# A change to a kernel

A Trainium2 kernel in raw Bass. Each change is traced through the code before it is run; then its result is given, and at the end why.

## The inputs

From the reference program:

~~~python
kernel_name = 'mk_decoder_postln_d1_seqx_r4_3c1b0a'
~~~

The reference program's inputs, by name, type and shape:

~~~text
x: float32 [16, 256, 256]
ctx_1024: float32 [16, 256, 256]
L0_attn_Wq: float32 [256, 256]
L0_attn_bq: float32 [256]
L0_attn_Wk: float32 [256, 256]
L0_attn_bk: float32 [256]
L0_attn_Wv: float32 [256, 256]
L0_attn_bv: float32 [256]
L0_attn_Wo: float32 [256, 256]
L0_attn_bo: float32 [256]
L0_xattn_in_proj_w: float32 [768, 256]
L0_xattn_in_proj_b: float32 [768]
L0_xattn_out_proj_w: float32 [256, 256]
L0_xattn_out_proj_b: float32 [256]
L0_ffn_router_weight: float32 [32, 256]
L0_ffn_router_bias: float32 [32]
L0_ffn_gate_w: float32 [32, 128, 256]
L0_ffn_up_w: float32 [32, 128, 256]
L0_ffn_down_w: float32 [32, 256, 128]
L0_ffn_shared_gate_w: float32 [256, 256]
L0_ffn_shared_up_w: float32 [256, 256]
L0_ffn_shared_down_w: float32 [256, 256]
~~~

## The kernel

This version passes the check below. Parts that the changes do not touch are left out, as marked.

~~~python
import numpy as np
import concourse.bass as bass
from concourse import mybir
from contextlib import ExitStack
P = 128
D = 256
DK = D // P
S = 256
T = S // P
H, HD = 16, 16
CH = 64
NP = H // 2
E, EI = 32, 128
GRP, GE = 4, E // 4
TOPK, TOPG = 4, 2
SH = 256
ROUTE_SCALE = 2.5
LN_EPS = 1e-5
BIG = 1e30
RW = D + 2
UNROLL = 8
ROWS = 16
YS = 4
FT = 2
STEPS = 12
VW = 2 * 2 * HD
SEMAPHORES = (
    "a_gb", "a_hg", "a_k", "a_norm", "a_num", "a_pTa", "a_pTb", "a_pr", "a_prT", "a_q", "a_sc", "a_sha", "a_shb",
    "a_tanh", "a_v", "a_vo", "a_x1", "a_x1T", "a_x2", "a_x2T", "a_xbT", "a_yb", "a_z", "g_frs", "g_iota", "g_pow1",
    "g_pow2", "g_row", "g_rs1", "g_rs2", "g_xc", "g_xc2", "ld_base", "ld_cT", "ld_const", "ld_qk", "ld_vo", "ld_w",
# ... lines 31 to 39 stand in the diff
    n = nseq * S
    blocks = (n * TOPK + E * (P - 1)) // P
    return n, P + n, blocks
def constants(nseq):
    n, region, blocks = shapes(nseq)
    p = np.arange(P)
    table = -(-blocks // UNROLL) * UNROLL
    parts = [
        np.eye(P),
        (p[:, None] < p[None, :]),
        np.ones((P, P)),
        (p[:, None] // HD % 2 == np.arange(2)[None]),
        np.concatenate([((np.arange(38)[None] - 6) % 8 // 2 == 0) & (p[:, None] // CH == (a + np.arange(38)[None]) % 2)
                        for a in range(2)], axis=1),
        np.concatenate([p[:, None] == 32 * q + np.arange(P)[None] // HD for q in range(4)], axis=1),
        np.tile(np.arange(E) * region + P + 1.0, (P, 1)),
        (p[:, None] <= np.arange(E)[None]),
        np.tile(np.arange(table), (P, 1)),
        p[:, None],
        n * TOPK + np.arange(blocks)[None, :] * P + p[:, None],
    ]
    at, out = 0, {}
    for name, a in zip(("ident", "before", "ones", "headmask", "denmask", "spread", "region", "upto", "blockno", "part", "nowhere"), parts):
        out[name] = (at, a.shape[1])
        at += a.shape[1]
    return out, np.concatenate([a.astype(np.float32) for a in parts], axis=1)
def build(nc, d, out):
    F32, I32 = mybir.dt.float32, mybir.dt.int32
    ALU, ACT, AX = mybir.AluOpType, mybir.ActivationFunctionType, mybir.AxisListType
    nseq = d["x"].shape[0]
    N, REGION, BLOCKS = shapes(nseq)
    CC, _ = constants(nseq)
    TABLE = CC["blockno"][1]
    TILES = N // P
    routed = nc.dram_tensor("routed", (E * REGION, RW), F32).ap()
    y = nc.dram_tensor("y", (TOPK * N + BLOCKS * P, D), F32).ap()
    base = nc.dram_tensor("base", (N, D), F32).ap()
    ctx = ExitStack()
    with ctx:
        def sb(name, shape, dt=F32):
            return ctx.enter_context(nc.sbuf_tensor(f"{name}_tile", shape, dt))
        def sem(name):
            return ctx.enter_context(nc.semaphore(name))
        banks = ctx.enter_context(nc.psum_tensor("banks", [P, 8, 512], F32))
        bank = [banks[:, b, :] for b in range(8)]
# ... lines 85 to 97 left out
        w_flat = w_expert[:, :, :].rearrange("p e n -> p (e n)")
        w_attn = w_flat[:, E * 3 * D - DK * 4 * D:].rearrange("p (k j n) -> p k j n", k=DK, j=4)
        bo_rows = w_flat[0:1, DK * 3 * P:DK * 3 * P + 2 * D].rearrange("p (j n) -> p j n", j=2)
        rep = w_flat[:, 0:DK * 3 * P].rearrange("p (k j n) -> p k j n", k=DK, j=3)
# ... lines 102 to 157 left out
        ve2 = [sa(f"ve2{u}", [P, T]) for u in range(2)]
        rs2 = sa("rs2", [P, T])
        x2 = [sa(f"x2{u}", [P, T, D]) for u in range(2)]
        x2T = sa("x2T", [P, DK, S])
        hs = sa("hs", [P, DK, S])
        acc_sb = sa("acc_sb", [P, T, D])
        row = sa("row", [P, TOPK, T, RW])
        sc = sa("sc", [P, T, E])
        sfc = sa("sfc", [P, T, E])
        g8 = sa("g8", [P, T, GRP, 8])
        gs = sa("gs", [P, T, GRP + 6])
        gm = sa("gm", [P, T, 8])
        gv = sa("gv", [P, T, 8])
        gr = sa("gr", [P, T, GRP + 6])
        gsel = sa("gsel", [P, T, GRP])
        tmp = sa("tmp", [P, T, E + 4])
        em = sa("em", [P, T, 8])
        ev = sa("ev", [P, T, 8])
        er = sa("er", [P, T, E + 4])
        msel = sa("msel", [P, T, E])
        wsum = sa("wsum", [P, T])
        wraw = sa("wraw", [P, T, E])
        mine = sa("mine", [P, T, TOPK, E])
        key = sa("key", [P, T, E])
        slot = sa("slot", [P, T, 8])
        idx = sa("idx", [P, T, TOPK], I32)
        ctx_a.close()
        past = sb("past", [E, TABLE])
        tab = sb("tab", [1, 4, TABLE])
        tab_i = sb("tab_i", [1, 2, TABLE], I32)
        onehot = sb("onehot", [E, TABLE])
        away = sb("away", [P, BLOCKS], I32)
# ... lines 190 to 198 stand in the diff
        base_sb = sb("base_sb", [P, TILES, D])
        f4 = [w_flat[:, u * TOPK * FT * D:(u + 1) * TOPK * FT * D].rearrange("p (k t d) -> p k t d", k=TOPK, t=FT)
              for u in range(STEPS)]
        fst = [sb(f"fst{u}", [P, FT, 6]) for u in range(STEPS)]
        fag = [sb(f"fag{u}", [P, FT, 2]) for u in range(STEPS)]
        fve = [sb(f"fve{u}", [P, FT]) for u in range(STEPS)]
        frs = [sb(f"frs{u}", [P, FT]) for u in range(STEPS)]
        fnmr = [sb(f"fnmr{u}", [P, FT]) for u in range(STEPS)]
        SEM = {name: sem(name) for name in SEMAPHORES}
        def after(e, semaphore, value):
            if value > 0:
                e.wait_ge(semaphore, value)
        class Own:
            def __init__(self, e, name):
                self.e, self.name, self.n = e, name, 0
            def __call__(self, ins):
                self.n += 1
                ins.then_inc(SEM[self.name], 1)
                self.e.wait_ge(SEM[self.name], self.n)
        def number(turn, u):
            return turn * UNROLL + u
        def values(engine, row, n):
            _, v = nc.values_load_multi_w_load_instructions(
                tab_i[0:1, row, n:n + UNROLL], engines=[engine], min_val=0, max_val=(E * REGION - P, (E - 1) * 3 * D)[row],
                skip_runtime_bounds_check_because="the table is clamped to the experts and their regions for any counts")
            return {n + u: v[u] for u in range(UNROLL)}
        blk = ctx.enter_context(nc.Block())
        def live(i):
            return 0 <= i < nseq
        def transpose(e, o, i):
            return e.transpose(o, i, ident)
        def pe_setup(e):
# ... lines 231 to 241 left out
            e.wait_ge(SEM["v_rep"], 1)
# ... lines 243 to 258 left out
        def pe_z(e, i):
            e.wait_ge(SEM["ld_xT"], 16 * (i + 1))
            after(e, SEM["a_pTb"], i - 1)
            after(e, SEM["v_key"], i - 3)
            after(e, SEM["v_mx"], i)
# ... lines 264 to 268 left out
        def pe_vo(e, i):
# ... lines 270 to 273 left out
            after(e, SEM["v_o"], i - 1)
# ... lines 275 to 295 left out
        def pe_av1(e, i):
            e.wait_ge(SEM["a_prT"], i + 1)
            e.wait_ge(SEM["a_vo"], i + 1)
            after(e, SEM["v_shb"], i)
# ... lines 300 to 304 left out
        def pe_x1T(e, i):
            e.wait_ge(SEM["a_x1"], i + 1)
            after(e, SEM["v_ve1"], min(i + 1, nseq))
# ... lines 308 to 311 left out
        def pe_k(e, i):
            e.wait_ge(SEM["ld_cT"], 16 * (i + 1))
            after(e, SEM["v_shb"], i)
# ... lines 315 to 339 left out
        def pe_scores2(e, i):
# ... lines 341 to 345 left out
            after(e, SEM["v_hs"], i - 2)
# ... lines 347 to 356 left out
        def pe_pTa(e, i):
            e.wait_ge(SEM["a_sha"], i + 1)
            after(e, SEM["v_shb"], min(i + 1, nseq))
# ... lines 360 to 364 left out
        def pe_pTb(e, i):
# ... lines 366 to 368 left out
            after(e, SEM["v_key"], i - 2)
            after(e, SEM["v_mx"], min(i + 2, nseq))
# ... lines 371 to 403 left out
        def pe_spread(e, i):
            e.wait_ge(SEM["v_rden"], i + 1)
            after(e, SEM["v_rden"], min(i + 1, nseq))
# ... lines 407 to 414 left out
        def pe_out2(e, i):
            e.wait_ge(SEM["v_o"], i + 1)
            after(e, SEM["v_h1"], i - 1)
            after(e, SEM["v_ve2"], i)
# ... lines 419 to 423 left out
        def pe_x2T(e, i):
            e.wait_ge(SEM["a_x2"], i + 1)
            after(e, SEM["a_sc"], i)
            after(e, SEM["v_o"], min(i + 2, nseq))
# ... lines 428 to 441 left out
        def pe_gate(e, i):
            e.wait_ge(SEM["a_x2T"], i + 1)
            e.wait_ge(SEM["ld_w"], 16 * 3)
            after(e, SEM["v_h1"], i)
            after(e, SEM["v_ve2"], min(i + 2, nseq))
# ... lines 447 to 451 left out
        def pe_up(e, i):
# ... lines 453 to 455 left out
            after(e, SEM["v_hs"], i)
# ... lines 457 to 461 left out
        def pe_shared_out(e, i):
            e.wait_ge(SEM["v_hs"], i + 1)
            after(e, SEM["a_num"], min(i + 3, nseq))
            after(e, SEM["a_q"], min(i + 4, nseq))
            after(e, SEM["a_vo"], min(i + 5, nseq))
            after(e, SEM["v_acc"], i)
            for t in range(T):
                for k in range(DK):
                    m = e.matmul(bank[0][:, t * D:(t + 1) * D], hs[:, k, t * P:(t + 1) * P], w_shared_out[:, k, :],
                                 start=k == 0, stop=k == DK - 1)
            m.then_inc(SEM["p_shout"], 1)
        def pe_rank(e, i):
            e.wait_ge(SEM["v_msel"], i + 1)
            after(e, SEM["a_pTb"], min(i + 3, nseq))
            after(e, SEM["v_key"], i)
            f = lambda a: a[:, :, :].rearrange("p t x -> p (t x)")
            e.matmul(bank[1][:, 0:T * E], c("before"), f(msel), start=True, stop=False)
            m = e.matmul(bank[1][:, 0:T * E], c("ones"), f(macc), start=False, stop=True)
            m.then_inc(SEM["p_rank"], 1)
        def pe_tables(e):
            e.wait_ge(SEM["v_key"], nseq)
            e.wait_ge(SEM["v_acc"], nseq)
            e.matmul(bank[7][0:E, 0:1], macc[:, 0, :], c("ones")[:, 0:1], start=True, stop=True)\
                .then_inc(SEM["p_tab"], 1)
            e.wait_ge(SEM["v_nblk"], 1)
            e.matmul(bank[7][0:E, 1:2], c("upto", E), nblk[:, :], start=True, stop=True).then_inc(SEM["p_tab"], 1)
            e.wait_ge(SEM["v_onehot"], 1)
            e.matmul(bank[5][0:1, 0:TABLE], counts[:, :], onehot[:, :], start=True, stop=True)
            e.matmul(bank[6][0:1, 0:TABLE], c("ones", E)[:, 0:1], past[:, :], start=True, stop=True)
            e.matmul(bank[6][0:1, TABLE:2 * TABLE], nblk[:, :], past[:, :], start=True, stop=True)\
                .then_inc(SEM["p_tab"], 1)
            e.wait_ge(SEM["v_adr"], 1)
            e.matmul(bank[5][:, 0:BLOCKS], c("ones", 1), tab[:, 3, 0:BLOCKS], start=True, stop=True)\
                .then_inc(SEM["p_tab"], 1)
# ... lines 496 to 510 stand in the diff
                                 xbT[u % 2][:, k * P:(k + 1) * P], start=k == 0, stop=k == DK - 1)
            m.then_inc(SEM["p_gu"], 1)
# ... lines 513 to 520 stand in the diff
            return a.rearrange("p t d -> p (t d)")
        def part(g, k):
            return flat(f4[g % STEPS][:, k, 0:OUTS[g][1], :])
        def base_rows(g):
            j, n = OUTS[g]
            return flat(base_sb[:, j:j + n, :])
        def sum_rows(g):
            return bank[g % 8][:, 0:OUTS[g][1] * D]
        def sync_out(e):
            for a in range(YS):
                e.wait_ge(SEM[f"st_y{a}"], 16 * ((BLOCKS - 1 - a) // YS + 1))
            for g, (j, n) in enumerate(OUTS):
                u = g % STEPS
                after(e, SEM[f"st_out{u}"], 16 * (g // STEPS))
                e.dma_start(f4[u][:, :, 0:n, :],
                            y[0:TOPK * N, :].rearrange("(k p j) d -> p k j d", k=TOPK, p=P)[:, :, j:j + n, :])\
                    .then_inc(SEM[f"ld_f{u}"], 16)
        def pe_out(e):
            def bases(g):
                e.matmul(sum_rows(g), ident, base_rows(g), start=True, stop=False)
            e.wait_ge(SEM["ld_base"], 16)
            e.wait_ge(SEM["a_xbT"], BLOCKS)
            bases(0)
            bases(1)
            e.wait_ge(SEM["v_hb"], BLOCKS)
            bases(2)
            bases(3)
            bases(4)
            bases(5)
            e.wait_ge(SEM["a_yb"], BLOCKS)
            bases(6)
            bases(7)
            for g in range(len(OUTS)):
                e.wait_ge(SEM[f"ld_f{g % STEPS}"], 16 * (g // STEPS + 1))
                after(e, SEM["v_sum"], g - 7)
# ... lines 556 to 558 left out
        def vec_out(e, ch):
            def sums(g):
# ... lines 561 to 565 left out
                e.tensor_tensor(part(g, 3), sum_rows(g), part(g, 3), ALU.add).then_inc(SEM["v_sum"], 1)
                e.wait_ge(SEM["v_sum"], g + 1)
# ... lines 568 to 573 left out
                e.tensor_scalar(fve[u][:, 0:n], fag[u][:, 0:n, 1], LN_EPS, None, ALU.add).then_inc(SEM["v_fve"], 1)
            def means(g):
                u, n = g % STEPS, OUTS[g][1]
                e.wait_ge(SEM["g_frs"], g + 1)
                e.scalar_tensor_tensor(fnmr[u][:, 0:n], fag[u][:, 0:n, 0], -1.0, frs[u][:, 0:n], ALU.mult, ALU.mult)\
                    .then_inc(SEM["v_nmr"], 1)
# ... lines 580 to 584 left out
        def pool_out(e):
            for g, (j, n) in enumerate(OUTS):
                u = g % STEPS
                e.wait_ge(SEM["v_fve"], g + 1)
                e.tensor_tensor(frs[u][:, 0:n], fve[u][:, 0:n], fhalf[:, 0:n], ALU.pow).then_inc(SEM["g_frs"], 1)
        def act_out(e):
            for g, (j, n) in enumerate(OUTS):
                u = g % STEPS
                e.wait_ge(SEM["v_nmr"], g + 1)
                for t in range(n):
                    m = e.activation(f4[u][:, 0, t, :], f4[u][:, 3, t, :], ACT.Identity, scale=frs[u][:, t:t + 1],
# ... lines 596 to 603 left out
        def _(e):
            pe_setup(e)
            e.wait_ge(SEM["v_setup"], 1)
            for t in range(nseq + 5):
# ... lines 608 to 613 left out
                if live(t):
                    if t == 0:
                        e.wait_ge(SEM["v_setup"], 2)
# ... lines 617 to 635 left out
                if live(t):
                    if t == 0:
                        e.wait_ge(SEM["v_setup"], 3)
# ... lines 639 to 659 left out
            e.wait_ge(SEM["v_tab"], 1)
# ... lines 661 to 666 left out
            for n in range(BLOCKS):
                b, u = n // UNROLL, n % UNROLL
                left = BLOCKS - n
                if n % UNROLL == UNROLL // 2 and left > UNROLL // 2:
                    w.update(values(mybir.EngineType.PE, 1, n + UNROLL // 2))
                if left > 3:
                    pe_xbT(e, b, u + 3)
                if left > 2:
                    pe_gu(e, b, u + 2)
                pe_down(e, b, u, w.pop(n))
# ... lines 677 to 685 left out
        def act_k(e, i):
            e.wait_ge(SEM["p_k"], i + 1)
            e.wait_ge(SEM["v_bk"], 1)
            after(e, SEM["p_s2"], i)
            for k in range(DK):
                for hh in range(2):
                    places = slice(0, 4, 3) if hh == 0 else slice(1, 3)
                    m = e.activation(
                        kM[:, k, :, :, :].rearrange("p (t a) h c -> p t (a h) c", a=2)[:, :, places, :],
                        bank[2][:, k * S:(k + 1) * S].rearrange("p (t a c) -> p t a c", a=2, c=CH),
                        ACT.Identity, scale=c("headmask")[:, hh:hh + 1], bias=bk_masked[:, k, hh:hh + 1])
# ... lines 697 to 709 left out
        def act_vo(e, i):
            e.wait_ge(SEM["p_vo"], i + 1)
            e.wait_ge(SEM["v_r"], i + 1)
# ... lines 713 to 716 left out
        def act_tanh(e, i):
            e.wait_ge(SEM["p_s1"], i + 1)
            e.wait_ge(SEM["v_r"], i + 1)
            after(e, SEM["a_pr"], i)
            after(e, SEM["v_mx"], i)
            for t in range(T):
                e.activation(t12[:, 0, t, :], bank[1][:, t * S:(t + 1) * S], ACT.Tanh, scale=0.5, bias=r_half[:, t:t + 1])
                m = e.activation(t12[:, 1, t, :], bank[1][:, t * S:(t + 1) * S], ACT.Tanh, bias=r_sb[:, t:t + 1])
            m.then_inc(SEM["a_tanh"], 1)
        def act_pr(e, i):
            e.wait_ge(SEM["v_mx"], i + 1)
            after(e, SEM["p_prT"], i)
            after(e, SEM["v_ve1"], i)
            for t in range(T):
                m = e.activation(pr[:, t, :], t12[:, 0, t, :], ACT.Exp, scale=0.1, bias=nmx[:, t:t + 1],
# ... lines 732 to 753 left out
        def act_sha(e, i):
            e.wait_ge(SEM["v_sha"], i + 1)
            f = sha[:, :, :].rearrange("p j x -> p (j x)")
            e.activation(f, f, ACT.Exp, scale=HD ** -0.5).then_inc(SEM["a_sha"], 1)
        def act_shb(e, i):
            e.wait_ge(SEM["v_shb"], i + 1)
            f = shb[:, :, :].rearrange("p j x -> p (j x)")
            e.activation(f, f, ACT.Exp, scale=HD ** -0.5).then_inc(SEM["a_shb"], 1)
# ... lines 762 to 769 left out
        def act_num(e, i):
            e.wait_ge(SEM["p_av2"], i + 1)
            after(e, SEM["p_out2"], i)
            after(e, SEM["v_o"], i)
            copy(e, num[:, :, :].rearrange("p a b -> p (a b)"), bank[0][:, :], "a_num")
        def act_norm1(e, i):
            e.wait_ge(SEM["g_rs1"], i + 1)
            after(e, SEM["g_xc2"], i)
            after(e, SEM["p_x1T"], i)
            for t in range(T):
                m = e.activation(x1[:, t, :], xc[:, t, :], ACT.Identity, scale=rs1[:, t:t + 1],
                                 bias=nmr1[:, t:t + 1])
            m.then_inc(SEM["a_x1"], 1)
        def act_norm2(e, i):
            e.wait_ge(SEM["g_rs2"], i + 1)
            after(e, SEM["g_row"], i - 1)
            after(e, SEM["p_x2T"], i - 1)
            after(e, SEM["v_acc"], i - 1)
            for t in range(T):
                m = e.activation(x2[i % 2][:, t, :], xc2[i % 2][:, t, :], ACT.Identity, scale=rs2[:, t:t + 1],
                                 bias=nmr2[:, t:t + 1])
            m.then_inc(SEM["a_x2"], 1)
        def act_sc(e, i):
            e.wait_ge(SEM["p_router"], i + 1)
            after(e, SEM["v_msel"], i)
            after(e, SEM["v_route"], i)
            e.activation(sc[:, :, :].rearrange("p a b -> p (a b)"), bank[7][:, 0:T * E], ACT.Tanh, scale=0.5)\
                .then_inc(SEM["a_sc"], 1)
        def act_gates(e, i):
            e.wait_ge(SEM["p_sg"], i + 1)
            after(e, SEM["p_shout"], i)
            after(e, SEM["v_h1"], i)
            after(e, SEM["v_hs"], i)
            e.activation(hs[:, :, :].rearrange("p a b -> p (a b)"), bank[6][:, :], ACT.Tanh, scale=0.5)\
                .then_inc(SEM["a_hg"], 1)
# ... lines 805 to 817 stand in the diff
            after(e, SEM[f"st_y{n % YS}"], 16 * (n // YS))
            e.activation(yb[n % YS][:, :], bank[6 + u % 2][:, 0:D], ACT.Copy, scale=rowsb[n % ROWS][:, D:D + 1])\
                .then_inc(SEM["a_yb"], 1)
        @blk.scalar
        def _(e):
            e.wait_ge(SEM["v_setup"], 1)
            for t in range(nseq + 5):
                if live(t - 3):
                    act_x2T(e, t - 3)
                if live(t):
                    act_z(e, t)
                if live(t):
                    act_vo(e, t)
                if live(t):
                    act_tanh(e, t)
                if live(t - 1):
                    act_sha(e, t - 1)
                if live(t - 3):
                    act_sc(e, t - 3)
                if live(t - 1):
                    act_shb(e, t - 1)
                if live(t):
                    act_pr(e, t)
                if live(t - 3):
                    act_gates(e, t - 3)
                if live(t):
                    act_prT(e, t)
                if live(t - 1):
                    act_pTa(e, t - 1)
                if live(t - 1):
                    act_pTb(e, t - 1)
                if live(t):
                    act_k(e, t)
# ... lines 851 to 862 left out
            e.wait_ge(SEM["v_tab"], 1)
# ... lines 864 to 868 left out
            for n in range(BLOCKS):
                b, u = n // UNROLL, n % UNROLL
                left = BLOCKS - n
                if left > 3:
                    act_xbT(e, b, u + 3)
                if left > 2:
# ... lines 875 to 877 left out
        def vec_r(e, i, ch):
# ... lines 879 to 881 left out
            after(e, SEM["v_mx"], i)
# ... lines 883 to 886 left out
            e.tensor_scalar(r_half[:, :], r_sb[:, :], 0.5, None, ALU.mult)
            e.tensor_scalar(r_neg[:, :], r_sb[:, :], -1.0, None, ALU.mult).then_inc(SEM["v_r"], 1)
        def vec_th(e, i, ch):
# ... lines 890 to 896 left out
            ch(e.scalar_tensor_tensor(f(t1), f(t2), 1.5, f(t1), ALU.mult, ALU.add))
            ch(e.tensor_reduce(mx[:, :], t1, AX.X, ALU.max))
            e.tensor_scalar(nmx[:, :], mx[:, :], -0.1, None, ALU.mult).then_inc(SEM["v_mx"], 1)
        def stats(e, ch, stats, aggr, neg, ve, told, src):
# ... lines 901 to 906 left out
            e.tensor_scalar(neg[:, :], aggr[:, :, 0], -1.0, None, ALU.mult)
            e.tensor_scalar(ve[:, :], aggr[:, :, 1], LN_EPS, None, ALU.add).then_inc(SEM[told], 1)
        def vec_x1(e, i, ch):
# ... lines 910 to 915 left out
            for t in range(T):
                m = e.scalar_tensor_tensor(xc[:, t, :], bank[5][:, t * D:(t + 1) * D], den[:, t:t + 1],
                                           xc[:, t, :], ALU.mult, ALU.add)
            ch(m)
            stats(e, ch, st1, ag1, neg1, ve1, "v_ve1", xc)
        def vec_mxa(e, i, ch):
            e.wait_ge(SEM["p_s2"], i + 1)
            m = e.tensor_reduce(mxa[:, :, :], banks[:, 2:6, 0:4 * CH].rearrange("p j (a b) -> p j a b", b=CH), AX.X, ALU.max)
            m.then_inc(SEM["v_mxa"], 1)
        def vec_sha(e, i, ch):
            e.wait_ge(SEM["v_mxa"], i + 1)
# ... lines 927 to 933 left out
            m.then_inc(SEM["v_sha"], 1)
        def vec_mxb(e, i, ch):
            e.wait_ge(SEM["p_s2"], i + 1)
            m = e.tensor_reduce(mxb[i % 2][:, :, :], banks[:, 2:6, 4 * CH:8 * CH].rearrange("p j (a b) -> p j a b", b=CH), AX.X, ALU.max)
            m.then_inc(SEM["v_mxb"], 1)
        def vec_shb(e, i, ch):
            e.wait_ge(SEM["v_mxb"], i + 1)
# ... lines 941 to 947 left out
            m.then_inc(SEM["v_shb"], 1)
        def vec_rden(e, i, ch):
            e.wait_ge(SEM["p_den"], i + 1)
            after(e, SEM["p_spread"], i - 1)
            e.reciprocal(rden[i % 2][:, :], bank[7][:, 0:P]).then_inc(SEM["v_rden"], 1)
        def vec_o(e, i, ch):
# ... lines 954 to 956 left out
            e.tensor_tensor(f, bank[7][:, :], f, ALU.mult).then_inc(SEM["v_o"], 1)
        def vec_x2(e, i, ch):
# ... lines 959 to 964 left out
            stats(e, ch, st2, ag2, neg2[i % 2], ve2[i % 2], "v_ve2", xc2[i % 2])
        def vec_route(e, i, ch):
            e.wait_ge(SEM["a_sc"], i + 1)
            after(e, SEM["v_msel"], i)
            ch(e.tensor_scalar(sc[:, :, :], sc[:, :, :], 0.5, 0.5, ALU.mult, ALU.add))
# ... lines 970 to 984 left out
            for t in range(T):
                m = e.tensor_tensor(tmp[:, t, 0:E].rearrange("p (a b) -> p a b", a=GRP),
                                    sfc[:, t, :].rearrange("p (a b) -> p a b", a=GRP),
                                    gsel[:, t, :].rearrange("p (a b) -> p a b", b=1).to_broadcast([P, GRP, GE]),
                                    ALU.mult)
# ... lines 990 to 997 left out
            m.then_inc(SEM["v_route"], 1)
        def vec_choice(e, i, ch):
            e.wait_ge(SEM["v_route"], i + 1)
            after(e, SEM["p_rank"], i)
            after(e, SEM["v_key"], i)
# ... lines 1003 to 1005 left out
            ch(e.tensor_tensor(wraw[:, :, :], sc[:, :, :], msel[:, :, :], ALU.mult))
# ... lines 1007 to 1009 left out
            for t in range(T):
                m = e.tensor_scalar(wraw[:, t, :], wraw[:, t, :], wsum[:, t:t + 1], 0.5 * ROUTE_SCALE,
                                    ALU.mult, ALU.mult)
            m.then_inc(SEM["v_msel"], 1)
        def vec_hs1(e, i, ch):
            e.wait_ge(SEM["a_hg"], i + 1)
            f = hs[:, :, :].rearrange("p a b -> p (a b)")
            e.scalar_tensor_tensor(f, f, 1.0, bank[6][:, :], ALU.add, ALU.mult).then_inc(SEM["v_h1"], 1)
        def vec_hs2(e, i, ch):
            e.wait_ge(SEM["p_su"], i + 1)
            e.wait_ge(SEM["v_h1"], i + 1)
            f = hs[:, :, :].rearrange("p a b -> p (a b)")
            e.tensor_tensor(f, f, bank[3][:, :], ALU.mult).then_inc(SEM["v_hs"], 1)
        def vec_key(e, i, ch):
# ... lines 1024 to 1028 left out
            ch(e.tensor_tensor(key[:, :, :], key[:, :, :], msel[:, :, :], ALU.mult))
# ... lines 1030 to 1036 left out
            ch(e.tensor_tensor(mine[:, :, :, :], mine[:, :, :, :],
                               wraw[:, :, :].rearrange("p t (k x) -> p t k x", k=1).to_broadcast([P, T, TOPK, E]),
                               ALU.mult))
# ... lines 1040 to 1042 left out
            e.tensor_scalar(idx[:, :, :], slot[:, :, 0:TOPK], -1.0, None, ALU.add).then_inc(SEM["v_idx1"], 1)
            e.tensor_scalar(row[:, :, :, D + 1].bitcast(I32), row[:, :, :, D + 1].bitcast(I32), float(T), None, ALU.add)
            e.tensor_reduce(row[:, :, :, D].rearrange("p k t -> p t k"), mine[:, :, :, :], AX.X, ALU.add)\
                .then_inc(SEM["v_key"], 1)
        def vec_acc(e, i, ch):
            e.wait_ge(SEM["p_shout"], i + 1)
            e.wait_ge(SEM["a_x2"], i + 1)
            after(e, SEM["st_base"], 16 * i)
            for t in range(T):
                m = e.scalar_tensor_tensor(acc_sb[:, t, :], bank[0][:, t * D:(t + 1) * D], 0.5, x2[i % 2][:, t, :],
                                           ALU.mult, ALU.add)
            m.then_inc(SEM["v_acc"], 1)
        def vec_tables(e, ch):
            e.wait_ge(SEM["p_tab"], 1)
            ch(e.tensor_copy(counts[:, :], bank[7][0:E, 0:1]))
            ch(e.tensor_scalar(cnt_i[:, :], counts[:, :], float(P - 1), None, ALU.add))
            ch(e.tensor_scalar(cnt_i[:, :], cnt_i[:, :], 7, None, ALU.logical_shift_right))
            e.tensor_copy(nblk[:, :], cnt_i[:, :]).then_inc(SEM["v_nblk"], 1)
            e.wait_ge(SEM["p_tab"], 2)
            ch(e.tensor_copy(upto[:, :], bank[7][0:E, 1:2]))
            e.tensor_tensor(start[:, :], upto[:, :], nblk[:, :], ALU.subtract)
            ch(e.tensor_scalar(past[:, :], c("blockno", E), upto[:, 0:1], None, ALU.is_ge))
            e.scalar_tensor_tensor(onehot[:, :], c("blockno", E), start[:, 0:1], past[:, :], ALU.is_ge, ALU.subtract)\
                .then_inc(SEM["v_onehot"], 1)
            e.wait_ge(SEM["p_tab"], 3)
            ch(e.tensor_tensor(tab[:, 0, :], c("blockno", 1), bank[6][0:1, TABLE:2 * TABLE], ALU.subtract))
            e.tensor_scalar(tab[:, 1, :], bank[6][0:1, 0:TABLE], float(E - 1), None, ALU.min)
            ch(e.tensor_scalar(tab[:, 2, :], bank[5][0:1, 0:TABLE], float(-P), None, ALU.add))
            e.scalar_tensor_tensor(tab[:, 3, :], tab[:, 0, :], float(P), tab[:, 2, :], ALU.mult, ALU.subtract)
            ch(e.scalar_tensor_tensor(tab[:, 0, :], tab[:, 0, :], float(P), tab[:, 2, :], ALU.mult, ALU.min))
            ch(e.scalar_tensor_tensor(tab[:, 0, :], tab[:, 1, :], float(REGION), tab[:, 0, :], ALU.mult, ALU.add))
            e.tensor_scalar(tab_i[:, 0, :], tab[:, 0, :], float(P), None, ALU.add).then_inc(SEM["v_adr"], 1)
            e.tensor_scalar(tab_i[:, 1, :], tab[:, 1, :], float(3 * D), None, ALU.mult).then_inc(SEM["v_tab"], 1)
            e.wait_ge(SEM["p_tab"], 4)
            ch(e.scalar_tensor_tensor(away[:, :], bank[5][:, 0:BLOCKS], c("part")[:, 0:1], c("nowhere"),
                                      ALU.is_gt, ALU.mult))
# ... lines 1079 to 1099 stand in the diff
            e.memset(half_neg[:, :], -0.5).then_inc(SEM["v_const"], 1)
            e.memset(zrow[:, :], 0.0).then_inc(SEM["v_zrow"], 1)
            e.wait_ge(SEM["v_zrow"], 1)
            e.wait_ge(SEM["ld_qk"], 16 * 2)
            for k in range(DK):
                for j, b in enumerate((b_attn[:, k, 0:1], b_attn[:, k, 2:3], b_attn[:, k, 3:4])):
                    m = e.tensor_scalar(rep[:, k, j, :], zrow[:, 0:P], b, None, ALU.add)
            m.then_inc(SEM["v_rep"], 1)
            e.wait_ge(SEM["p_setup"], 1)
            e.tensor_copy(g_qk[:, :, :].rearrange("p a b -> p (a b)"), bank[3][:, :])
            e.tensor_copy(g_vo[:, :, D], bank[4][:, DK:2 * DK])
            e.tensor_copy(g_bias[:, :, :], bank[4][:, 0:4].rearrange("p (j k) -> p k j", j=2)).then_inc(SEM["v_setup"], 1)
            e.wait_ge(SEM["p_setup"], 2)
            e.tensor_copy(g_vo[:, :, 0:D], bank[5][:, :].rearrange("p (a b) -> p a b", a=DK))
            e.tensor_copy(c_bqbk[:, :], bank[6][:, 0:1]).then_inc(SEM["v_setup"], 1)
            e.memset(fhalf[:, :], -0.5)
            e.memset(gs[:, :, :], -BIG)
            e.memset(gv[:, :, :], -BIG)
            e.memset(tmp[:, :, :], -BIG)
            e.memset(ev[:, :, :], -BIG)
            e.memset(vM[:, :, :, :], 0.0)
            ch(e.memset(macc[:, :, :], 0.0))
            e.wait_ge(SEM["g_iota"], 1)
            ch(e.tensor_copy(row[:, :, :, D + 1].bitcast(I32), dest_id[:, :, :]))
            e.wait_ge(SEM["ld_const"], 16 * 5)
            for k in range(DK):
                for hh in range(2):
                    m = e.tensor_scalar(bk_masked[:, k, hh:hh + 1], c("headmask")[:, hh:hh + 1], b_cross[:, k, 1:2], None,
                                        ALU.mult)
            m.then_inc(SEM["v_bk"], 1)
            for t in range(nseq + 5):
                if live(t - 1):
# ... lines 1132 to 1140 left out
                if live(t):
                    vec_th(e, t, ch)
                    if t == 0:
                        e.wait_ge(SEM["p_setup"], 3)
                        e.tensor_copy(c_out[:, :, :].rearrange("p a b -> p (a b)"), bank[6][:, :])\
                            .then_inc(SEM["v_setup"], 1)
                if live(t - 4):
                    vec_acc(e, t - 4, ch)
                if live(t - 3):
                    vec_route(e, t - 3, ch)
                if live(t):
                    vec_x1(e, t, ch)
                if live(t - 3):
                    vec_choice(e, t - 3, ch)
                if live(t - 1):
                    vec_rden(e, t - 1, ch)
                if live(t - 3):
                    vec_hs1(e, t - 3, ch)
                if live(t - 3):
                    vec_hs2(e, t - 3, ch)
                if live(t - 1):
                    vec_o(e, t - 1, ch)
                if live(t - 3):
                    vec_key(e, t - 3, ch)
                if live(t - 1):
                    vec_x2(e, t - 1, ch)
            vec_tables(e, ch)
            e.wait_ge(SEM["v_tab"], 1)
            e.wait_ge(SEM["ld_we"], 16 * nseq)
            w = values(mybir.EngineType.DVE, 1, 0)
            for n in range(WG):
                vec_wgu(e, 0, n, w.pop(n))
            for n in range(2):
                vec_idx(e, n)
            vec_hb(e, 0, 0)
            for n in range(BLOCKS):
                b, u = n // UNROLL, n % UNROLL
# ... lines 1178 to 1187 stand in the diff
        def pool_xc(e, i):
            e.wait_ge(SEM["ld_x"], 16 * (i + 1))
            after(e, SEM["a_x1"], i)
            after(e, SEM["g_rs1"], i)
            after(e, SEM["v_ve1"], i)
            for t in range(T):
                m = e.tensor_tensor(xc[:, t, :], x_sb[:, t, :], c_out[:, 0, :], ALU.add)
            m.then_inc(SEM["g_xc"], 1)
        def pool_rs1(e, i):
            e.wait_ge(SEM["v_ve1"], i + 1)
            after(e, SEM["a_x1"], i)
            e.tensor_tensor(rs1[:, :], ve1[:, :], half_neg[:, :], ALU.pow).then_inc(SEM["g_pow1"], 1)
            e.wait_ge(SEM["g_pow1"], i + 1)
            e.tensor_tensor(nmr1[:, :], neg1[:, :], rs1[:, :], ALU.mult).then_inc(SEM["g_rs1"], 1)
        def pool_rs2(e, i):
            e.wait_ge(SEM["v_ve2"], i + 1)
            after(e, SEM["a_x2"], i)
            e.tensor_tensor(rs2[:, :], ve2[i % 2][:, :], half_neg[:, :], ALU.pow).then_inc(SEM["g_pow2"], 1)
            e.wait_ge(SEM["g_pow2"], i + 1)
            e.tensor_tensor(nmr2[:, :], neg2[i % 2][:, :], rs2[:, :], ALU.mult).then_inc(SEM["g_rs2"], 1)
        def pool_row(e, i):
            e.wait_ge(SEM["a_x2"], i + 1)
            after(e, SEM["st_rowa"], 16 * TOPK * i)
            after(e, SEM["st_rowb"], 16 * TOPK * i)
            for k in range(TOPK):
                m = e.tensor_copy(row[:, k, :, 0:D], x2[i % 2][:, :, :])
            m.then_inc(SEM["g_row"], 1)
        def pool_xc2(e, i):
            e.wait_ge(SEM["a_x1"], i + 1)
            after(e, SEM["a_x2"], i - 1)
            after(e, SEM["g_rs2"], i - 1)
            after(e, SEM["v_ve2"], i - 1)
            for t in range(T):
                m = e.tensor_tensor(xc2[i % 2][:, t, :], x1[:, t, :], c_out[:, 1, :], ALU.add)
            m.then_inc(SEM["g_xc2"], 1)
        def pool_scattera(e, i):
            e.wait_ge(SEM["v_key"], i + 1)
            after(e, SEM["p_s2"], min(i + 4, nseq))
            for k in range(TOPK):
                e.indirect_dma_start(routed, bass.IndirectOffsetOnAxis(ap=idx[:, 0, k:k + 1], axis=0),
                                     row[:, k, 0, :], None).then_inc(SEM["st_rowa"], 16)
        def pool_scatterb(e, i):
            e.wait_ge(SEM["v_key"], i + 1)
            after(e, SEM["p_s2"], min(i + 4, nseq))
            for k in range(TOPK):
                e.indirect_dma_start(routed, bass.IndirectOffsetOnAxis(ap=idx[:, 1, k:k + 1], axis=0),
                                     row[:, k, 1, :], None).then_inc(SEM["st_rowb"], 16)
        @blk.gpsimd
        def _(e):
            e.iota(dest_id[:, :, :], [[N, TOPK], [1, T]], base=-T, channel_multiplier=TILES).then_inc(SEM["g_iota"], 1)
            e.wait_ge(SEM["v_setup"], 3)
            e.wait_ge(SEM["v_const"], 1)
            for t in range(nseq + 5):
                if live(t):
                    pool_xc(e, t)
                if live(t - 3):
                    pool_rs2(e, t - 3)
                if live(t - 4):
                    pool_scattera(e, t - 4)
                if live(t - 1):
                    pool_xc2(e, t - 1)
                if live(t - 4):
                    pool_scatterb(e, t - 4)
                if live(t):
                    pool_rs1(e, t)
                if live(t - 3):
# ... lines 1254 to 1260 stand in the diff
        @blk.sync
        def _(e):
            def load_xT(e, i):
                after(e, SEM["p_s1"], i)
                after(e, SEM["p_vo"], i)
                after(e, SEM["p_z"], i)
                e.dma_start(xT[:, :, :], d["xT"][bass.ds(i, 1), :, :].rearrange("a p (k s) -> p (a k) s", k=DK))\
                    .then_inc(SEM["ld_xT"], 16)
            def load_x(e, i):
                after(e, SEM["g_xc"], i)
                e.dma_start(x_sb[:, :, :], d["x"][bass.ds(i, 1), :, :].rearrange("a (t p) d -> p (a t) d", p=P))\
                    .then_inc(SEM["ld_x"], 16)
            def load_c(e, i):
                after(e, SEM["p_k"], i)
                after(e, SEM["p_v"], i)
                e.dma_start(cT[:, :, :, :, :].rearrange("p k t a s -> p (k t a s)"),
                            d["ctxT"][bass.ds(i, 1), :, :].rearrange("a p s -> p (a s)"))\
                    .then_inc(SEM["ld_cT"], 16)
            def store_acc(e, i):
                e.wait_ge(SEM["v_acc"], i + 1)
                e.dma_start(base.rearrange("(p j) d -> p j d", p=P)[:, i * T:(i + 1) * T, :], acc_sb[:, :, :])\
                    .then_inc(SEM["st_base"], 16)
            def load_rest(e, i):
                if i == 0:
                    e.wait_ge(SEM["v_setup"], 3)
                    e.wait_ge(SEM["v_zrow"], 1)
                    e.dma_start(routed.rearrange("(e r) w -> r e w", e=E)[0:P, :, :],
                                zrow[:, :].rearrange("p (e w) -> p e w", e=1).to_broadcast([P, E, RW]))\
                        .then_inc(SEM["st_zrow"], 16)
                share = E // nseq * 3 * D
                e.dma_start(w_flat[:, bass.ds(i * share, share)],
                            d["w_expert"].rearrange("p e n -> p (e n)")[:, bass.ds(i * share, share)])\
                    .then_inc(SEM["ld_we"], 16)
            e.dma_start(w_attn[:, :, 0:2, :], d["w_attn"][:, :, 0:2, :]).then_inc(SEM["ld_qk"], 16)
            e.dma_start(b_attn[:, :, :], d["b_attn"]).then_inc(SEM["ld_qk"], 16)
            load_xT(e, 0)
            e.dma_start(w_attn[:, :, 2:4, :], d["w_attn"][:, :, 2:4, :]).then_inc(SEM["ld_vo"], 16)
            e.dma_start(const[:, :], d["const"]).then_inc(SEM["ld_const"], 16)
            e.dma_start(b_cross[:, :, :], d["b_cross"]).then_inc(SEM["ld_const"], 16)
            e.dma_start(bo_rows[:, :, :], d["bo_rows"]).then_inc(SEM["ld_const"], 16)
            e.dma_start(w_cross[:, :, :, :], d["w_cross"]).then_inc(SEM["ld_const"], 16)
            e.dma_start(bias_router[:, :], d["bias_router"]).then_inc(SEM["ld_const"], 16)
            load_c(e, 0)
            load_x(e, 0)
            e.dma_start(w_router[:, :, :], d["w_router"]).then_inc(SEM["ld_w"], 16)
            e.dma_start(w_shared_in[:, :, :], d["w_shared_in"]).then_inc(SEM["ld_w"], 16)
            e.dma_start(w_shared_out[:, :, :], d["w_shared_out"]).then_inc(SEM["ld_w"], 16)
            for t in range(nseq + 5):
                if live(t) and t > 0:
                    load_xT(e, t)
                if live(t) and t > 0:
                    load_x(e, t)
                if live(t) and t > 0:
                    load_c(e, t)
                if live(t - 5):
                    store_acc(e, t - 5)
                if live(t - 1):
                    load_rest(e, t - 1)
            e.wait_ge(SEM["v_adr"], 1)
            e.wait_ge(SEM["st_zrow"], 16)
            e.wait_ge(SEM["st_rowa"], 16 * TOPK * nseq)
            e.wait_ge(SEM["st_rowb"], 16 * TOPK * nseq)
            for n in range(BLOCKS):
# ... lines 1324 to 1330 stand in the diff
                    e.wait_ge(SEM["st_base"], 16 * nseq)
                    e.dma_start(base_sb[:, :, :], base.rearrange("(p j) d -> p j d", p=P)).then_inc(SEM["ld_base"], 16)
            sync_out(e)
_SHARED = ("w_attn", "b_attn", "b_cross", "bo_rows", "w_cross", "bias_router", "w_router", "w_shared_in",
           "w_shared_out", "w_expert")
def layouts(i):
    f = lambda n: np.asarray(i[n])
    rows = lambda w: w.reshape(DK, P, *w.shape[1:]).swapaxes(0, 1)
    x, ctx = f("x"), f("ctx_1024")
    cols = lambda a: a.transpose(0, 2, 1).reshape(-1, DK, P, S).transpose(0, 2, 1, 3).reshape(-1, P, DK * S)
    ip, ib = f("L0_xattn_in_proj_w"), f("L0_xattn_in_proj_b")
    gu = np.concatenate([f("L0_ffn_gate_w"), f("L0_ffn_up_w")], axis=1)
    gu = gu.transpose(2, 0, 1).reshape(DK, P, E, 2 * EI).transpose(1, 2, 0, 3).reshape(P, E, 2 * D)
    return {
        "x": x,
        "xT": cols(x),
        "ctxT": cols(ctx).reshape(-1, P, DK * T, 2, CH)[:, :, :, [0, 1, 0], :].reshape(-1, P, 3 * DK * T * CH),
        "w_attn": np.stack([rows(f("L0_attn_Wq")), rows(f("L0_attn_Wk")), rows(f("L0_attn_Wv")),
                            rows(f("L0_attn_Wo").T)], axis=2),
        "b_attn": np.stack([rows(f("L0_attn_bq")), rows(f("L0_attn_bk")), rows(f("L0_attn_bv")),
                            rows(ib[2 * D:])], axis=2),
        "b_cross": np.stack([rows(ib[:D]), rows(ib[D:2 * D])], axis=2),
        "bo_rows": np.stack([f("L0_attn_bo"), f("L0_xattn_out_proj_b")])[None],
        "w_cross": np.stack([rows(ip[:D].T), rows(ip[D:2 * D].T), rows(ip[2 * D:].T),
                             rows(f("L0_xattn_out_proj_w").T)], axis=2),
        "bias_router": np.tile(f("L0_ffn_router_bias"), (P, 1)),
        "w_router": rows(f("L0_ffn_router_weight").T),
        "w_shared_in": rows(np.concatenate([f("L0_ffn_shared_gate_w"), f("L0_ffn_shared_up_w")], axis=0).T),
        "w_shared_out": rows(f("L0_ffn_shared_down_w").T),
        "w_expert": np.concatenate([gu, f("L0_ffn_down_w").transpose(2, 0, 1)], axis=2),
        "const": constants(x.shape[0])[1],
    }
# ... lines 1363 to 1374 left out
~~~

## The check

Each version is built for the chip and then run in the instruction-level simulator with its race detector on. The run must end, and the outputs must be finite and agree with the reference within bounds. A version can fail by a data race, a semaphore race, a deadlock, NaN or inf, wrong values, a read of memory that it has not written, or a refusal by the build. The simulator fills memory that was never written with NaN and refuses most reads of bytes that still belong to an earlier tile. The race detector takes semaphore waits and drains, with what follows from them, as order. Queue order serves between TensorE's matmuls and transposes, except in the row-tile case below; on another engine it does not order a compute instruction's write after an earlier compute instruction's read, whatever the distance. It also counts as data races, when nothing orders them, two engines on one PSUM bank and 32-partition quadrant, reads included; two matmuls from different row tiles of one tiling mode into one bank and quadrant; and two Pool instructions in which different Q7 cores both read or both write the same 16 partitions, the cores being counted from each operand's start partition. A wait on an engine's compute instruction covers its earlier compute instructions. Most reads of SBUF or PSUM bytes last written under another tensor's name are refused, padding included.

## Change 1, to the kernel above

~~~diff
--- before.py
+++ after.py
@@ -31,9 +31,9 @@
     "ld_we", "ld_x", "ld_xT", "p_av1", "p_av2", "p_den", "p_down", "p_gu", "p_k", "p_out2", "p_pTa", "p_pTb",
     "p_prT", "p_q", "p_rank", "p_router", "p_s1", "p_s2", "p_setup", "p_sg", "p_shout", "p_spread", "p_su", "p_sum",
     "p_tab", "p_v", "p_vo", "p_x1T", "p_x2T", "p_xbT", "p_z", "st_base", "st_rowa", "st_rowb", "st_zrow", "v_acc",
-    "v_adr", "v_bk", "v_const", "v_fve", "v_h1", "v_hb", "v_hb1", "v_hs", "v_idx", "v_idx1", "v_key", "v_msel",
-    "v_mx", "v_mxa", "v_mxb", "v_nblk", "v_nmr", "v_o", "v_onehot", "v_own", "v_r", "v_rden", "v_rep", "v_route",
-    "v_setup", "v_sha", "v_shb", "v_sum", "v_tab", "v_ve1", "v_ve2", "v_wgu", "v_zrow",
+    "v_adr", "v_bk", "v_const", "v_fve", "v_h1", "v_hb", "v_hb1", "v_hs", "v_idx1", "v_key", "v_msel", "v_mx",
+    "v_mxa", "v_mxb", "v_nblk", "v_nmr", "v_o", "v_onehot", "v_own", "v_r", "v_rden", "v_rep", "v_route", "v_setup",
+    "v_sha", "v_shb", "v_sum", "v_tab", "v_ve1", "v_ve2", "v_wgu", "v_zrow",
     *(f"{n}{u}" for n in ("ld_f", "st_out") for u in range(STEPS)),
     *(f"ld_row{u}" for u in range(ROWS)), *(f"st_y{u}" for u in range(YS)))
 def shapes(nseq):
@@ -190,9 +190,9 @@
         rowsb = [sb(f"rowsb{u}", [P, RW]) for u in range(ROWS)]
         idcol = [sb(f"idcol{u}", [P, 1], I32) for u in range(ROWS)]
         xbT = [sb(f"xbT{u}", [P, D]) for u in range(2)]
-        gb = [sb(f"gb{u}", [P, EI]) for u in range(2)]
+        gb = [sb(f"gb{u}", [P, EI]) for u in range(4)]
         hb1 = [sb(f"hb1_{u}", [P, EI]) for u in range(2)]
-        hb = [sb(f"hb{u}", [P, EI]) for u in range(2)]
+        hb = [sb(f"hb{u}", [P, EI]) for u in range(4)]
         WG = 4
         wgu = [sb(f"wgu{u}", [P, DK * D]) for u in range(WG)]
         yb = [sb(f"yb{u}", [P, D]) for u in range(YS)]
@@ -496,15 +496,14 @@
         def pe_xbT(e, b, u):
             n = number(b, u)
             e.wait_ge(SEM[f"ld_row{n % ROWS}"], 16 * (n // ROWS + 1))
-            after(e, SEM["a_xbT"], n - 1)
             for k in range(DK):
                 m = transpose(e, bank[u % 2][:, k * P:(k + 1) * P], rowsb[n % ROWS][:, k * P:(k + 1) * P])
             m.then_inc(SEM["p_xbT"], 1)
         def pe_gu(e, b, u):
             n = number(b, u)
             e.wait_ge(SEM["a_xbT"], n + 1)
-            e.wait_ge(SEM["v_wgu"], n + 1)
-            after(e, SEM["v_hb"], n - 3)
+            if n < WG - 1:
+                e.wait_ge(SEM["v_wgu"], n + 1)
             for h in range(2):
                 for k in range(DK):
                     m = e.matmul(bank[2 + u % 4][:, h * P:(h + 1) * P], wgu[u % WG][:, k * D + h * EI:k * D + (h + 1) * EI],
@@ -513,8 +512,9 @@
         def pe_down(e, b, u, w):
             n = number(b, u)
             e.wait_ge(SEM["v_hb"], n + 1)
-            after(e, SEM["a_yb"], n - 1)
-            e.matmul(bank[6 + u % 2][:, 0:D], hb[u % 2][:, :], w_flat[:, bass.ds(w + 2 * D, D)],
+            if BLOCKS - n <= 2:
+                e.wait_ge(SEM["a_yb"], n - 1)
+            e.matmul(bank[6 + u % 2][:, 0:D], hb[u % 4][:, :], w_flat[:, bass.ds(w + 2 * D, D)],
                      start=True, stop=True).then_inc(SEM["p_down"], 1)
         OUTS = [(j, min(FT, TILES - 1 - j)) for j in range(0, TILES - 1, FT)] + [(TILES - 1, 1)]
         def flat(a):
@@ -805,13 +805,11 @@
         def act_xbT(e, b, u):
             n = number(b, u)
             e.wait_ge(SEM["p_xbT"], n + 1)
-            after(e, SEM["p_gu"], n - 1)
             copy(e, xbT[u % 2][:, :], bank[u % 2][:, 0:D], "a_xbT")
         def act_gb(e, b, u):
             n = number(b, u)
             e.wait_ge(SEM["p_gu"], n + 1)
-            after(e, SEM["v_hb"], n - 1)
-            e.activation(gb[u % 2][:, :], bank[2 + u % 4][:, 0:EI], ACT.Tanh, scale=0.5).then_inc(SEM["a_gb"], 1)
+            e.activation(gb[u % 4][:, :], bank[2 + u % 4][:, 0:EI], ACT.Tanh, scale=0.5).then_inc(SEM["a_gb"], 1)
         def act_yb(e, b, u):
             n = number(b, u)
             e.wait_ge(SEM["p_down"], n + 1)
@@ -1079,21 +1077,20 @@
         def vec_hb(e, b, u):
             n = number(b, u)
             e.wait_ge(SEM["a_gb"], n + 1)
-            e.scalar_tensor_tensor(hb1[u % 2][:, :], gb[u % 2][:, :], 1.0, bank[2 + u % 4][:, 0:EI],
+            e.scalar_tensor_tensor(hb1[u % 2][:, :], gb[u % 4][:, :], 1.0, bank[2 + u % 4][:, 0:EI],
                                    ALU.add, ALU.mult).then_inc(SEM["v_hb1"], 1)
             e.wait_ge(SEM["v_hb1"], n + 1)
-            after(e, SEM["p_down"], n - 1)
-            e.tensor_tensor(hb[u % 2][:, :], hb1[u % 2][:, :], bank[2 + u % 4][:, EI:2 * EI], ALU.mult)\
+            e.tensor_tensor(hb[u % 4][:, :], hb1[u % 2][:, :], bank[2 + u % 4][:, EI:2 * EI], ALU.mult)\
                 .then_inc(SEM["v_hb"], 1)
         def vec_idx(e, n):
             e.wait_ge(SEM[f"ld_row{n % ROWS}"], 16 * (n // ROWS + 1))
-            after(e, SEM[f"st_y{n % YS}"], 16 * ((n - ROWS) // YS + 1))
             e.tensor_tensor(idcol[n % ROWS][:, :], rowsb[n % ROWS][:, D + 1:RW].bitcast(I32), away[:, n:n + 1],
-                            ALU.max).then_inc(SEM["v_idx"], 1)
+                            ALU.max)
         def vec_wgu(e, b, u, w):
             n = number(b, u)
-            after(e, SEM["p_gu"], n - WG + 1)
-            e.tensor_copy(wgu[u % WG][:, :], w_flat[:, bass.ds(w, DK * D)]).then_inc(SEM["v_wgu"], 1)
+            m = e.tensor_copy(wgu[u % WG][:, :], w_flat[:, bass.ds(w, DK * D)])
+            if n < WG:
+                m.then_inc(SEM["v_wgu"], 1)
         @blk.vector
         def _(e):
             ch = Own(e, "v_own")
@@ -1178,10 +1175,10 @@
                 left = BLOCKS - n
                 if n % UNROLL == 2 and left > 6:
                     w.update(values(mybir.EngineType.DVE, 1, n + 6))
+                if left > WG:
+                    vec_wgu(e, b, u + WG, w.pop(n + WG))
                 if left > 1:
                     vec_hb(e, b, u + 1)
-                if left > WG:
-                    vec_wgu(e, b, u + WG, w.pop(n + WG))
                 if left > 2:
                     vec_idx(e, n + 2)
             vec_out(e, ch)
@@ -1254,7 +1251,6 @@
                     pool_row(e, t - 3)
             for n in range(BLOCKS):
                 e.wait_ge(SEM["a_yb"], n + 1)
-                e.wait_ge(SEM["v_idx"], n + 1)
                 e.indirect_dma_start(y, bass.IndirectOffsetOnAxis(ap=idcol[n % ROWS][:, :], axis=0), yb[n % YS][:, :],
                                      None).then_inc(SEM[f"st_y{n % YS}"], 16)
             pool_out(e)
@@ -1324,7 +1320,6 @@
                 if n % UNROLL == 0:
                     at = values(mybir.EngineType.SP, 0, n)
                 if n >= ROWS:
-                    e.wait_ge(SEM["p_xbT"], n - ROWS + 1)
                     e.wait_ge(SEM[f"st_y{n % YS}"], 16 * ((n - ROWS) // YS + 1))
                 e.dma_start(rowsb[n % ROWS][:, :], routed[bass.ds(at[n], P), :]).then_inc(SEM[f"ld_row{n % ROWS}"], 16)
                 if n == ROWS:
~~~

### Trace

1. The hunks in order.
 - Semaphore list: `v_idx` goes.
 - Buffers: `gb` and `hb` grow from 2 to 4 slots, which adds 4 × 512 B = 2 KiB per partition.
 - `pe_xbT`: loses the `a_xbT` wait (banks 0-1).
 - `pe_gu`: `v_wgu` is waited on only for n < 3; the `v_hb` wait goes (banks 2-5, `wgu`).
 - `pe_down`: `a_yb` is waited on only in the last two blocks (banks 6-7); `hb[u % 4]`.
 - `act_xbT`: loses `p_gu`. `act_gb`: loses `v_hb` and uses `gb[u % 4]`.
 - `vec_hb`: loses `p_down`. `vec_idx`: loses its `st_y` wait and its increment. `vec_wgu`: loses `p_gu` and increments only for n < 4.
 - Vector loop: `vec_wgu(n+4)` now precedes `vec_hb(n+1)`.
 - Pool loop: loses `v_idx`. Sync loop: loses `p_xbT`.

2. Queue orders.
 - PE trip m: xbT(m+3), gu(m+2), down(m).
 - ACT trip m: xbT(m+3), then under `if left > 2` the unprinted lines 875-877, which by shape hold gb(m+2) and yb(m).
 - DVE: wgu(0..3), idx(0), idx(1), hb(0), then trip m: wgu(m+4), hb(m+1), idx(m+2).
 - UNROLL is 8, so u mod 2 and u mod 4 equal n mod 2 and n mod 4, including for u+3.

3. Does gu(n) read a finished `wgu[n % 4]`?
 - n = 0, 1, 2 wait for `v_wgu` 1, 2, 3.
 - gu(3) runs in trip 1, after down(0), whose `e.wait_ge(SEM["v_hb"], n + 1)` needs hb(0). wgu(3) precedes hb(0) on DVE, and the check lets a wait cover an engine's earlier instructions.
 - gu(4) follows down(1), which needs hb(1) from trip 0. wgu(4) was issued just before hb(1), because of the swap.
 - In general gu(n) follows down(n-3), which needs hb(n-3), and wgu(n) sits right before it. With the old order hb(1) would not have covered wgu(4); the swap supplies exactly that.
 - At the end, wgu(BLOCKS-1) comes in trip BLOCKS-5, before hb(BLOCKS-4). The same relation holds.

4. Can wgu(n+4) overwrite weights that gu(n) still reads? It is issued in trip n, after hb(n) of trip n-1. That hb passed `e.wait_ge(SEM["a_gb"], n + 1)`, gb(n) had passed `p_gu` n+1, and so gu(n) is complete. For n = 0, hb(0) in the prologue does this.

5. Banks 2-5: gu(n) needs hb(n-4) and gb(n-4) finished.
 - down(n-3) ahead of it needs `v_hb` >= n-2, one more than the removed n-3. hb(n-4) itself followed gb(n-4).
 - gu(3) uses bank 5, which `vec_tables` read for `away`; down(0)'s `v_hb` wait covers that read. gu(0) to gu(2) keep `v_wgu`, later than the tables on DVE. No two engines meet on a bank here.

6. Banks 0-1: xbT(n) needs `a_xbT` >= n-1.
 - In trip n-4, gu(n-2) waited for `e.wait_ge(SEM["a_xbT"], n + 1)` with its own number n-2, that is n-1. The value is exact.
 - xbT(3) in trip 0 follows gu(1), which waited for 2. That is enough.
 - xbT(2) lies in the prologue, lines 661-666, which are left out. It needs gu(0) before it. Extending the loop backward gives xbT0, xbT1, gu0, xbT2, gu1, but three transposes first would leave bank 0 written beside ACT's copy. The deciding line is not printed, so this stays open as a risk.

7. The `xbT[n % 2]` buffer: `act_xbT(n)` overwrites what gu(n-2) reads. It waits for `p_xbT` n+1, and PE issued gu(n-2) before xbT(n). The skill page "TensorE: Matmul & The Clock Gate" says matmuls start and complete in program order, so the count covers the read. n = 2 rests on the same unprinted prologue.

8. Banks 6-7: down(n) needs `a_yb` >= n-1.
 - While BLOCKS-n > 2, gu(n+2) in the same trip waits for `a_xbT` n+3. ACT's xbT(n+2) is in trip n-1, after yb(n-2) of trip n-2.
 - For n = 2: gu(4) needs xbT(4), ACT trip 1, after yb(0).
 - For n = BLOCKS-3, gu(BLOCKS-1) still runs. For BLOCKS-2 and BLOCKS-1 it does not, and `if BLOCKS - n <= 2:` supplies the wait. The boundary matches `left > 2`.

9. `gb[n % 4]`: gb(n) replaces what hb(n-4) read. It waits for `p_gu` n+1; gu(n) came after down(n-3), which had `v_hb` >= n-2. `hb[n % 4]`: hb(n) replaces what down(n-4) read. Its `a_gb` wait leads to gu(n), later on PE than down(n-3) and down(n-4). With two slots this would have failed, since down(n-2) comes after gu(n). Four slots are sufficient.

10. `hb1` keeps two slots. Is the write of hb1(n) ordered after the read in hb(n-2)? Queue order would not serve on DVE, but hb(n-1) waited for `v_hb1` n, whose instruction follows the read of hb(n-2). Ordered.

11. Index column.
 - Pool's DMA n waits for `a_yb` n+1, hence down(n), hence `v_hb` n+1. hb(n) is in DVE trip n-1, idx(n) in trip n-2.
 - idx(0) and idx(1) precede hb(0); idx(2) in trip 0 precedes hb(2) in trip 1. The last, idx(BLOCKS-1) in trip BLOCKS-3, precedes hb(BLOCKS-1).
 - Rewriting `idcol[n % 16]` waits for `ld_row` of block n. Sync issued that load only after `st_y` reached 16*((n-16)//4+1), which includes scatter n-16. The full count is used, as "DMA: Bandwidth & Descriptors" requires, and yb's own `st_y` wait keeps one DMA in flight per such semaphore.

12. `rowsb` reload: readers are xbT(n-16), yb(n-16) and idx(n-16). Completed scatter n-16 implies yb, then down, then on PE the earlier xbT, and by step 11 also idx. The `st_y` wait alone covers all three.

13. Tail: `sync_out` overwrites `w_flat` through `f4` after all `st_y`. That implies all down reads and, through `v_hb` BLOCKS, all wgu reads. No printed line still uses `v_idx`. `v_wgu` gets four increments and waits up to 3.

14. Liveness and build.
 - Waits were only removed or kept; the moved `vec_wgu` waits on nothing, so no cycle appears.
 - Its pops: w[8] at trip 4, loaded at trip 2.
 - The 2 KiB growth moves `wgu`, `yb` and `base_sb` over other closed phase-A tiles. Lines 102-157 are out, so neither the total nor the overlap with `acc_sb` or `row` can be formed. This is a small risk.

15. Weighing: each removed wait has a substitute chain in the printed loops, and the slot counts and the swap are enough for the chains. The riskiest access is gu(n)'s read of `wgu` without `v_wgu`, closed by `e.wait_ge(SEM["v_hb"], n + 1)` in down(n-3) together with the swapped order. Among what remains are the unprinted prologue order and the shifted addresses, either of which would show as a data race. The forecast is a pass.

Verdict before the run: it passes the check (chance of passing: 86 in 100).

### Result

The version passed the check. It also gave the right result on a Trainium2 chip.

## Why change 1 passed

A near version failed with a data race:

~~~text
PsumBankConflict: PSUM bank conflict (core 0): PE WRITE(banks) and the earlier Activation READ(banks) both use PSUM bank 7, partitions 0-31, and nothing orders them: the earlier instruction is Activation instruction #1081 and engine PE is only synchronized with Activation instructions through #1080.
Prior Instruction I-9528 : ACT Activation wait:S[st_y3]>=608 out=[dt.float32@yb3_tile_set:[[256, 128], [1, 256]]] in=[dt.float32@banks_set+3584:[[4096, 128], [1, 256]], 0, dt.float32@rowsb11_tile_set+256:[[258, 128], [1, 1]], 0] func=ActivationFunctionType.Copy  update:S[a_yb]++1
[cut]
~~~

From that version to this one:

~~~diff
--- before.py
+++ after.py
@@ -513,4 +513,6 @@
             n = number(b, u)
             e.wait_ge(SEM["v_hb"], n + 1)
+            if BLOCKS - n <= 2:
+                e.wait_ge(SEM["a_yb"], n - 1)
             e.matmul(bank[6 + u % 2][:, 0:D], hb[u % 4][:, :], w_flat[:, bass.ds(w + 2 * D, D)],
                      start=True, stop=True).then_inc(SEM["p_down"], 1)
~~~

The easiest place to break is the pair of PSUM banks that `pe_down` writes, `bank[6 + u % 2]`. Block n reuses the bank that `act_yb` reads for block n-2.

In most trips PE knows that read is over. `pe_gu` for n+2, issued just before, waits for `a_xbT` n+3, and Activation issues that copy after yb(n-2). The last two blocks have no such `pe_gu`. There `if BLOCKS - n <= 2:` with `e.wait_ge(SEM["a_yb"], n - 1)` supplies the order.

The near version lacks those two lines, and its message fits them. `S[st_y3]>=608`, `rowsb11` and `banks_set+3584` give n = 155 and bank 7. The PE writer is likely down(157). That would be BLOCKS-2 if nseq is 16 (BLOCKS 159); nseq is not printed. Its `v_hb` wait reaches gb(157), which likely is #1080, directly before yb(155), #1081. The missing wait would be for `a_yb` 156.

The rule is the check's: two engines on one bank and quadrant must be ordered. The PSUM page gives the same hazard on hardware. The other removed waits are implied by longer chains, such as down(n-3)'s `v_hb` wait. Four `gb` and `hb` slots and the earlier `vec_wgu` make those chains long enough.

The trace in hindsight. The forecast was right. Step 8 decided it: it derived the missing `pe_gu` in the last two blocks and the boundary that the added lines match, which is what the near version's message shows. Step 15 named the `wgu` read as the riskiest access instead; step 3 closes that one correctly with the swapped order.



Steps 2, 6 and 7 rested on left-out lines: the Activation loop's tail and the PE prologue order. Step 14 left the space total and the overlap with earlier tiles open. The pass settles these for the check: the build had room, and the prologue and the moved tiles raised no race. The chip run shows a right result there, not the absence of every hazard.

To carry over. When a semaphore wait is removed because a neighbouring instruction's wait implies it, check the last trips of the pipelined loop, where that neighbour is no longer issued, and confirm that the kept wait starts exactly there.
